# A change to a kernel

A Trainium2 kernel in raw Bass. Each change is traced through the code before it is run; then its result is given, and at the end why.

## The inputs

From the reference program:

~~~python
kernel_name = 'mk_xattn_ffn_d2_seqx_r4_f005d8'
~~~

The reference program's inputs, by name, type and shape:

~~~text
x: float32 [4, 512, 512]
ctx_1024: float32 [4, 512, 256]
L0_xattn_Wq: float32 [512, 2048]
L0_xattn_Wk: float32 [256, 2048]
L0_xattn_Wv: float32 [256, 2048]
L0_xattn_Wo: float32 [2048, 512]
L0_xattn_gq: float32 [128]
L0_xattn_gk: float32 [128]
L0_ffn_SU_ug: float32 [512]
L0_ffn_SU_dp: float32 [2048]
L0_ffn_Wscale_ug: float32 [4096]
L0_ffn_Wscale_dp: float32 [512]
L0_ffn_W_up: float32 [2048, 512]
L0_ffn_W_gate: float32 [2048, 512]
L0_ffn_W_down: float32 [512, 2048]
L1_xattn_in_proj_w: float32 [512, 256]
L1_xattn_conv_w: float32 [512, 4]
L1_xattn_conv_b: float32 [512]
L1_xattn_x_proj_w: float32 [48, 512]
L1_xattn_dt_proj_w: float32 [512, 16]
L1_xattn_dt_proj_b: float32 [512]
L1_xattn_A_log: float32 [512, 16]
L1_xattn_D: float32 [512]
L1_ffn_Wr: float32 [16, 512]
L1_ffn_bias: float32 [16]
L1_ffn_Wg: float32 [16, 512, 256]
L1_ffn_Wu: float32 [16, 512, 256]
L1_ffn_Wd: float32 [16, 256, 512]
L1_ffn_sWg: float32 [512, 256]
L1_ffn_sWu: float32 [512, 256]
L1_ffn_sWd: float32 [256, 512]
~~~

## The kernel

This version passes the check below. Parts that the changes do not touch are left out, as marked.

~~~python
from contextlib import ExitStack
import concourse.bass as bass
from concourse import mybir
F32 = mybir.dt.float32
F32R = mybir.dt.float32r
ALU = mybir.AluOpType
ACT = mybir.ActivationFunctionType
AX_X = mybir.AxisListType.X
P = 128
B = 4
S = 512
TB = S // P
DIM = 512
KD = DIM // P
CD = 256
KC = CD // P
# ... lines 17 to 19 left out
    def __init__(self, eng, sem, base=0):
        self.eng, self.sem, self.base, self.n = eng, sem, base, 0
# ... lines 22 to 39 left out
    def sb(self, name, shape, dt=F32):
        return self.stack.enter_context(self.nc.sbuf_tensor(f"{self.stage}_{name}", shape, dt))
# ... lines 42 to 46 left out
    def ps(self, name, shape, dt=F32):
        return self.stack.enter_context(self.nc.psum_tensor(f"{self.stage}_{name}", shape, dt))
    def sem(self, name):
        self.sems.append(self.nc.alloc_semaphore(f"{self.stage}_{name}"))
        return self.sems[-1]
# ... lines 52 to 56 left out
def split_product(pe, out, lhs, rhs, start, stop):
    (lh, ll), (rh, rl) = lhs, rhs
    pe.matmul(out, lh, rh, start=start, stop=False)
    pe.matmul(out, lh, rl, start=False, stop=False)
    return pe.matmul(out, ll, rh, start=False, stop=stop)
# ... lines 62 to 72 left out
def stage_norm(nc, stage, xs, xT, ident, x=None, ctx=None, ctxT=None, rowsout=None):
    with Scope(nc, stage) as m:
        ident_sb = m.sb("ident", [P, P])
# ... lines 76 to 85 left out
        s_ident = m.sem("ident_in")
# ... lines 87 to 195 left out
def stage_attention(nc, xs, xT, ctxT, Wq, Wk, Wv, Wo, gq, gk, W_gate, W_up, guT, ident):
    D = P
    HP = 2
# ... lines 199 to 202 left out
    scale = D ** -0.5
# ... lines 204 to 210 left out
    with Scope(nc, "att") as m:
        ident_sb = m.sb("ident", [P, P])
# ... lines 213 to 240 left out
        bias = m.sb("bias", [P, TB * HP])
# ... lines 242 to 247 left out
        s_const = m.sem("const_in")
# ... lines 249 to 281 left out
        with m.block() as block:
# ... lines 283 to 325 left out
            def _(pe):
# ... lines 327 to 350 left out
                def turn_k(h, bank):
                    for t in range(TB):
                        tr = pe.transpose(ps_w[bank][:, t * P:(t + 1) * P], kn[:, t, h, :], ident_sb[:, :])
                    tr.then_inc(s_kt, 1)
                def sums_q():
                    for n in range(HP * TB):
                        h, t = divmod(n, TB)
                        mm = pe.matmul(ps_o[:, n:n + 1], qsq[:, h, t * P:(t + 1) * P], ones[:, :], start=True, stop=True)
                    mm.then_inc(s_ss, 1)
                def turn_p(i, b, h, k):
# ... lines 361 to 364 left out
                    for t in range(TB):
                        tr = pe.transpose(ps_pt[(b + n) % 2][:, t, :], probs[:, h * TB + t, k * P:(k + 1) * P], ident_sb[:, :])
                    tr.then_inc(s_pt, 1)
                def turn_ffn(hp, i, b):
                    pe.wait_ge(s_fraw, 16 * (i + 1))
                    pe.wait_ge(s_ptlo, TURNS * i + TB + 1)
                    for k in range(KD):
                        tr = pe.transpose(ps_pt[(b + TB) % 2][:, k, :], fraw[:, k * P:(k + 1) * P], ident_sb[:, :])
                    tr.then_inc(s_pt, 1)
                def pv(i, h):
                    pe.wait_ge(s_ptlo, TURNS * i + (TB + 1) * h + TB + 2)
                    d = slice(h * D, (h + 1) * D)
                    for k in range(TB):
                        mm = split_product(pe, ps_o[:, :], (v[:, 0, k, d], v[:, 1, k, d]),
                                           (pT[:, 0, k, :], pT[:, 1, k, :]), k == 0, k == TB - 1)
                    mm.then_inc(s_pv, 1)
                def project(hp, t, bank):
                    rows = slice(t * P, (t + 1) * P)
                    for h in range(HP):
                        mm = split_product(pe, ps_w[bank][:, :], (oT[:, 0, h, rows], oT[:, 1, h, rows]),
                                           (wo[:, hp % 2, 0, h, :], wo[:, hp % 2, 1, h, :]), h == 0, h == HP - 1)
                    mm.then_inc(s_y, 1)
                pe.wait_ge(s_const, 48)
# ... lines 388 to 408 left out
                def iteration(hp, b, last):
# ... lines 410 to 434 left out
                    turn_p(i, b, 0, 2)
                    turn_p(i, b, 0, 3)
# ... lines 437 to 442 stand in the diff
                    if not last:
                        pe.wait_ge(s_kn, j + 1)
# ... lines 445 to 451 stand in the diff
                        pe.wait_ge(s_qlo, 2 * j + 2)
                        kv(cx, "v", 0, 0, s_v)
# ... lines 454 to 480 left out
            def _(act):
                def copy_k(j, half):
                    act.wait_ge(s_k, 2 * j + half + 1)
                    act.copy(kn[:, 2 * half:2 * half + 2, :, :], ps_w[half][:, :]).then_inc(s_kc, 1)
                def q_parts(j, h):
                    bank = ps_w[(2, 0)[h]]
                    act.wait_ge(s_q, 2 * j + h + 1)
                    act.copy(qT[:, 0, h, :], bank[:, :]).then_inc(s_qhi, 1)
                    act.activation(qsq[:, h, :], bank[:, :], ACT.Square).then_inc(s_qsq, 1)
                def kt_hi(j, h):
                    act.wait_ge(s_kt, 2 * j + h + 1)
                    act.activation(kT[:, 0, h, :], ps_w[1 + h][:, :], ACT.Copy, scale=gain[:, 0:1]).then_inc(s_kthi, 1)
                def v_hi(j, half):
                    act.wait_ge(s_v, 2 * j + half + 1)
                    act.copy(v[:, 0, 2 * half:2 * half + 2, :], ps_w[half][:, :]).then_inc(s_vhi, 1)
                def exp(i, n):
                    act.wait_ge(s_max, 8 * i + n + 1)
                    act.activation(probs[:, n, :], ps_s[n % 2][:, :], ACT.Exp, bias=bias[:, n:n + 1],
                                   scale=rq[:, n:n + 1], accum_out=sums[:, n:n + 1]).then_inc(s_exp, 1)
                def pt_hi(i, b, h, k):
                    n = (TB + 1) * h + k
                    act.wait_ge(s_pt, TURNS * i + n + 1)
                    act.copy(pT[:, 0, k, :], ps_pt[(b + n) % 2][:, :, :]).then_inc(s_pthi, 1)
                def ffn_hi(hp, i, b):
                    act.wait_ge(s_pt, TURNS * i + TB + 1)
                    act.wait_ge(s_fst, 16 * (i + 1))
                    act.copy(fT[:, 0, :, :], ps_pt[(b + TB) % 2][:, :, :]).then_inc(s_fhi, 1)
                def o_hi(i, h):
                    act.wait_ge(s_pv, 2 * i + h + 1)
                    act.copy(oT[:, 0, h, :], ps_o[:, :]).then_inc(s_ohi, 1)
# ... lines 511 to 523 left out
                def iteration(hp, b, last):
# ... lines 525 to 539 left out
                    if not last:
                        q_parts(j, 0)
# ... lines 542 to 552 stand in the diff
                    if not last:
                        v_hi(j, 0)
# ... lines 555 to 560 left out
            def _(pool):
# ... lines 562 to 568 left out
                def newton(own, out, value, guess, work):
                    cur = guess
                    for _ in range(NEWTON):
# ... lines 572 to 575 left out
                        own.mark(pool.tensor_scalar(work, work, -0.5, 1.5, ALU.mult, ALU.add))
# ... lines 577 to 617 left out
            def _(dve):
                def split_w(own, hp, cols):
                    dve.wait_ge(s_raw, 48 * (hp + 1))
                    own.after(dve.tensor_copy(w[:, 0, cols], raw[:, cols]))
                    dve.tensor_tensor(w[:, 1, cols], raw[:, cols], w[:, 0, cols].bitcast(F32),
                                      ALU.subtract).then_inc(s_w, 1)
                KV, Q = slice(NQ, NQ + 2 * NKV), slice(0, NQ)
                def split_wo(own, hp):
                    dve.wait_ge(s_rawo, 16 * (hp + 1))
                    own.after(dve.tensor_copy(wo[:, hp % 2, 0, :, :], raw_o[:, :, :]))
                    dve.tensor_tensor(wo[:, hp % 2, 1, :, :], raw_o[:, :, :], wo[:, hp % 2, 0, :, :].bitcast(F32),
                                      ALU.subtract).then_inc(s_wo, 1)
                def row_max(own, i, n):
                    dve.wait_ge(s_s, 8 * i + n + 1)
                    own.after(dve.tensor_reduce(nmax[:, n:n + 1], ps_s[n % 2][:, :], AX_X, ALU.max, negate=True))
                    dve.tensor_tensor(bias[:, n:n + 1], nmax[:, n:n + 1], rq[:, n:n + 1], ALU.mult).then_inc(s_max, 1)
# ... lines 634 to 655 left out
                def kt_lo(j, h):
                    dve.wait_ge(s_kthi, 2 * j + h + 1)
                    dve.scalar_tensor_tensor(kT[:, 1, h, :], ps_w[1 + h][:, :], gain[:, 0:1],
                                             kT[:, 0, h, :].bitcast(F32), ALU.mult, ALU.subtract).then_inc(s_ktlo, 1)
                def v_lo(j, half):
                    dve.wait_ge(s_vhi, 2 * j + half + 1)
                    rows = slice(2 * half, 2 * half + 2)
                    dve.tensor_tensor(v[:, 1, rows, :], ps_w[half][:, :].rearrange("p (a n) -> p a n", a=2),
                                      v[:, 0, rows, :].bitcast(F32), ALU.subtract).then_inc(s_vlo, 1)
                def sum_q(own, j):
                    dve.wait_ge(s_ss, j + 1)
                    ins = dve.tensor_scalar(qss[:, :], ps_o[:, 0:TB * HP], 1.0 / D, RMS_EPS, ALU.mult, ALU.add)
# ... lines 668 to 670 left out
                def pt_lo(i, b, h, k):
                    dve.wait_ge(s_pthi, 8 * i + 4 * h + k + 1)
                    dve.tensor_tensor(pT[:, 1, k, :], ps_pt[(b + (TB + 1) * h + k) % 2][:, :, :].rearrange("p t n -> p (t n)"),
                                      pT[:, 0, k, :].bitcast(F32), ALU.subtract).then_inc(s_ptlo, 1)
                def ffn_lo(i, b):
                    dve.wait_ge(s_fhi, i + 1)
                    dve.tensor_tensor(fT[:, 1, :, :], ps_pt[(b + TB) % 2][:, :, :], fT[:, 0, :, :].bitcast(F32),
                                      ALU.subtract).then_inc(s_ptlo, 1)
                def o_lo(i, h):
                    dve.wait_ge(s_ohi, 2 * i + h + 1)
                    dve.tensor_tensor(oT[:, 1, h, :], ps_o[:, :], oT[:, 0, h, :].bitcast(F32),
                                      ALU.subtract).then_inc(s_olo, 1)
                def add_y(i, b, t):
                    dve.wait_ge(s_y, 4 * i + t + 1)
                    row = xs[:, b * TB + t, :]
                    dve.tensor_tensor(row, ps_w[(2, 0, 1, 2)[t]][:, :], row, ALU.add).then_inc(s_yadd, 1)
# ... lines 687 to 692 left out
                dve.wait_ge(s_const, 48)
                dve.scalar_tensor_tensor(gain[:, :], gains[:, 0:1], scale, gains[:, 1:2], ALU.mult,
# ... lines 695 to 713 left out
                def iteration(own, hp, b, last):
# ... lines 715 to 737 left out
                        q_lo(j, 0)
                    row_recip(i, 7)
# ... lines 740 to 750 stand in the diff
                    if not last:
                        sum_q(own, j)
# ... lines 753 to 778 left out
STATES = 16
RANK = 16
ET = DIM // P
def stage_prep(nc, xs, uT0, hs, wdT, W_down, Wscale_dp, SU, ctxT, in_proj, conv_w, conv_b, x_proj, dt_proj, dt_bias,
               u_d, delta_d, du_d, bc_d, ident, had):
    INTER = W_down.shape[1]
    NB = INTER // P
    AG = NB // KD
    LEVELS = NB.bit_length() - 1
    assert LEVELS % 2 == 0
    NX = RANK + 2 * STATES
    TAPS = conv_w.shape[1]
    SC = DIM ** -0.5
    with Scope(nc, "prep") as m:
        ident_sb = m.sb("ident", [P, P])
        had_f = m.sb("had_f", [P, P])
        had_r = m.sb("had", [P, P], F32R)
# ... lines 796 to 804 stand in the diff
        dt_raw = m.sb("dt_raw", [P, ET, RANK])
        inT = m.sb("inT", [P, 2, KC, DIM], F32R)
        xT = m.sb("xT", [P, ET, NX])
        dtT = m.sb("dtT", [RANK, DIM])
        taps = m.sb("taps", [P, ET, TAPS])
# ... lines 810 to 816 stand in the diff
        soft = m.sb("soft", [P, ET, S])
        relu = [m.sb(f"relu{i}", [P, ET, S]) for i in range(2)]
        du = m.sb("du", [P, ET, S])
# ... lines 820 to 823 left out
        newton = m.sb("newton", [P, TB])
        rstd = m.sb("rstd", [P, TB])
# ... lines 826 to 839 stand in the diff
        s_t, s_te, s_tl = m.sem("turned"), m.sem("turned_out"), m.sem("turned_lo")
        s_cx = [m.sem(f"cx_in{i}") for i in range(2)]
        s_x, s_conv, s_u, s_dve = m.sem("x"), m.sem("conv"), m.sem("u"), m.sem("dve_steps")
        s_d, s_dbl = m.sem("dbl_made"), m.sem("dbl_copied")
        s_z, s_mag, s_relu = m.sem("z"), m.sem("mag_done"), m.sem("relu_done")
        s_ex, s_soft, s_delta, s_du = m.sem("exp_done"), m.sem("ln_done"), m.sem("delta_done"), m.sem("du_done")
        s_st = [m.sem(f"stored_{n}") for n in ("bc", "delta", "du")]
        s_ust = [m.sem(f"stored_u{i}") for i in range(2)]
        s_rs, s_nrm, s_tr, s_nT = m.sem("rstd_done"), m.sem("normed"), m.sem("transposed"), m.sem("transposed_out")
        s_rot, s_rhi, s_rlo = m.sem("rotated"), m.sem("rotated_hi"), m.sem("rotated_lo")
        with m.block() as block:
# ... lines 851 to 859 stand in the diff
                    sp.dma_start(cx[b % 2][:, :, :, :].bitcast(F32), ctxT[b]).then_inc(s_cx[b % 2], 16)
                def store_u(b):
                    sp.wait_ge(s_u, ET * (b + 1))
                    sp.dma_start(u_d[b], us[b % 2][:, :, :]).then_inc(s_ust[b % 2], 16)
                def store_bc(b):
                    sp.wait_ge(s_dbl, b + 1)
                    sp.dma_start(bc_d[b], dbl[RANK:NX, :]).then_inc(s_st[0], 16)
                def store_delta(b):
                    sp.wait_ge(s_delta, b + 1)
                    sp.dma_start(delta_d[b], relu[b % 2][:, :, :]).then_inc(s_st[1], 16)
                    sp.wait_ge(s_du, b + 1)
                    sp.dma_start(du_d[b], du[:, :, :]).then_inc(s_st[2], 16)
# ... lines 872 to 903 stand in the diff
                store_bc(2)
                store_down(3)
                store_u(3)
                store_delta(2)
                store_bc(3)
                store_delta(3)
                for q in s_st:
                    sp.wait_ge(q, 16 * B)
                for i in range(2):
                    sp.wait_ge(s_ust[i], 16 * B // 2)
                sp.wait_ge(s_wst, 16 * KD)
            @block.tensor
            def _(pe):
                def turn_down(n):
                    k, g = divmod(n, AG)
                    if g == 0:
                        pe.wait_ge(s_ws, k + 1)
                    if n >= 2:
# ... lines 922 to 944 stand in the diff
                    pe.wait_ge(s_u, ET * (b + 1))
                    if b:
                        pe.wait_ge(s_dbl, b)
                    for t in range(ET):
                        mm = pe.matmul(ps_d[0:NX, :], xT[:, t, :], us[b % 2][:, t, :], start=(t == 0), stop=(t == ET - 1))
                    mm.then_inc(s_d, 1)
                def step_size(b, t):
                    n = b * ET + t
                    if t == 0:
# ... lines 954 to 959 stand in the diff
                    pe.wait_ge(s_nrm, t + 1)
                    if t >= 2:
                        pe.wait_ge(s_nT, t - 1)
                    for k in range(KD):
                        tr = pe.transpose(turned[t % 2][:, k * P:(k + 1) * P], normed[t % 2][:, k * P:(k + 1) * P], ident_sb[:, :])
                    tr.then_inc(s_tr, 1)
                def rotate(o):
                    if o == 0:
                        pe.wait_ge(s_hs, 2 * KD)
                    if o < 2:
                        pe.wait_ge(s_nT, TB)
                    else:
                        pe.wait_ge(s_rlo, o - 1)
                    for k in range(KD):
# ... lines 974 to 1046 stand in the diff
                        act.wait_ge(s_st[0], 16 * b)
                        act.wait_ge(s_z, ET * b)
                    act.copy(dbl[:, :], ps_d[0:NX, :]).then_inc(s_dbl, 1)
                def parts(b, t):
                    n = b * ET + t
                    act.wait_ge(s_z, n + 1)
                    if b and t == 0:
                        act.wait_ge(s_soft, b)
                    act.activation(mag[:, t, :], ps_z[n % 2][:, :], ACT.Abs, bias=db[:, t:t + 1]).then_inc(s_mag, 1)
                    if b >= 2 and t == 0:
                        act.wait_ge(s_st[1], 16 * (b - 1))
                        act.wait_ge(s_du, b - 1)
                    act.activation(relu[b % 2][:, t, :], ps_z[n % 2][:, :], ACT.Relu, bias=db[:, t:t + 1]).then_inc(s_relu, 1)
                def softplus(b):
                    act.wait_ge(s_mag, ET * (b + 1))
                    act.activation(mag[:, :, :], mag[:, :, :], ACT.Exp, scale=-1.0).then_inc(s_ex, 1)
# ... lines 1063 to 1069 stand in the diff
                    if t >= 2:
                        act.wait_ge(s_tr, t - 1)
                    act.activation(normed[t % 2][:, :], xs[:, t, :], ACT.Identity, bias=shift[:, t:t + 1],
                                   scale=rstd[:, t:t + 1]).then_inc(s_nrm, 1)
# ... lines 1074 to 1130 stand in the diff
                        for two, op in ((0, ALU.add), (1, ALU.subtract)):
                            pool.tensor_tensor(d_v[:, :, two, :], s_v[:, :, 0, :], s_v[:, :, 1, :], op).then_inc(s_bf, 1)
            @block.vector
            def _(dve):
# ... lines 1135 to 1148 stand in the diff
                        ins = dve.scalar_tensor_tensor(c[:, j:S], x[:, 0:S - j], taps[:, t, i:i + 1], c[:, j:S], ALU.mult, ALU.add)
                        if j < TAPS - 1:
# ... lines 1151 to 1164 stand in the diff
                    own.wait()
                    for t in range(TB):
                        own.mark(dve.bn_aggr(meanvar[:, t, :], stats[:, t, :]))
                    own.wait()
                    own.after(dve.tensor_scalar(var_eps[:, :], meanvar[:, :, 1], LN_EPS, None, ALU.add))
                    newton_rsqrt(dve, own, rstd[:, :], var_eps[:, :], guess[:, :], newton[:, :])
                    dve.scalar_tensor_tensor(shift[:, :], meanvar[:, :, 0], -1.0, rstd[:, :], ALU.mult,
                                             ALU.mult).then_inc(s_rs, 1)
                def rotated_lo(o):
# ... lines 1174 to 1205 stand in the diff
    INTER = SU_dp.shape[0]
    BLOCKS = INTER // P
    ALL = B * BLOCKS
    CHUNK = 4
    UNITS = BLOCKS * ET
    GU, ROWS, RING, BANKS = 3, 3, 4, 2
    DELTAS, DUS = 6, 8
    LAG = CHUNK - 1
    SC = DIM ** -0.5
    assert BLOCKS == STATES
    def unit(q):
        p, k = divmod(q, UNITS)
# ... lines 1218 to 1222 left out
    with Scope(nc, "mix") as m:
        ident_sb = m.sb("ident", [P, P])
# ... lines 1225 to 1237 left out
        work = [m.sb(f"work{i}", [P, DIM]) for i in range(2)]
# ... lines 1239 to 1241 left out
        wd = [m.sb(f"wd{i}", [P, CHUNK, DIM]) for i in range(2)]
        sil = [m.sb(f"sil{i}", [P, S]) for i in range(2)]
        hT = [m.sb(f"hT{i}", [P, CHUNK, S]) for i in range(2)]
        delta = [m.sb(f"delta{i}", [P, S]) for i in range(DELTAS)]
        du = [m.sb(f"du{i}", [P, S]) for i in range(DUS)]
# ... lines 1247 to 1249 left out
        ps_g = [m.ps(f"gate{i}", [P, S]) for i in range(2)]
        ps_u = m.ps("up", [P, S])
        ps_y = m.ps("down", [P, DIM])
        state = [m.ps(f"state{i}", [P, S]) for i in range(BANKS)]
        spare = [m.ps(f"spare{i}", [P, DIM]) for i in range(2)]
        s_const = m.sem("const_in")
# ... lines 1256 to 1260 left out
        s_delta = [m.sem(f"delta_in{i}") for i in range(DELTAS)]
        s_du = [m.sem(f"du_in{i}") for i in range(DUS)]
        s_u = [m.sem(f"u_in{i}") for i in range(2)]
# ... lines 1264 to 1269 left out
        s_rot, s_rhi, s_rlo = m.sem("rotated"), m.sem("rotated_hi"), m.sem("rotated_lo")
        s_skip, s_yd = m.sem("skipped"), m.sem("skip_added")
        s_z, s_gat, s_gt, s_res = m.sem("z_done"), m.sem("gated"), m.sem("gated_turned"), m.sem("res_done")
        with m.block() as block:
            @block.sync
            def _(sp):
# ... lines 1276 to 1283 left out
                def load_rows(g):
                    b, n = divmod(g, STATES)
# ... lines 1286 to 1384 left out
                def turn(b, t):
                    pe.wait_ge(s_nrm, TB * (b - 1) + t + 1)
                    if t >= 2:
                        pe.wait_ge(s_nT, TB * (b - 1) + t - 1)
                    elif b >= 2:
                        pe.wait_ge(s_rlo, KD * (b - 1))
                        if b >= 3:
                            pe.wait_ge(s_res, TB * (b - 2))
                    for k in range(KD):
                        tr = pe.transpose(spare[t % 2][:, k * P:(k + 1) * P], work[t % 2][:, k * P:(k + 1) * P], ident_sb[:, :])
                    tr.then_inc(s_tr, 1)
                def rotate(b, o):
                    if o < 2:
                        pe.wait_ge(s_nT, TB * b)
                    else:
                        pe.wait_ge(s_rlo, KD * (b - 1) + o - 1)
                    for k in range(KD):
                        g = 0 if hadamard_sign(k, o) > 0 else 1
                        mm = pe.matmul(spare[o % 2][:, :], hs[:, g, k, :], normT[:, k, :], start=(k == 0), stop=(k == KD - 1))
                    mm.then_inc(s_rot, 1)
# ... lines 1405 to 1476 left out
                def norm(b, t):
                    if t == 0:
                        act.wait_ge(s_rs, b)
                    if t >= 2:
                        act.wait_ge(s_tr, TB * (b - 1) + t - 1)
                    elif b >= 2:
                        act.wait_ge(s_yd, ET * (b - 2) + t + 3)
                    act.activation(work[t % 2][:, :], xs[:, b * TB + t, :], ACT.Identity, bias=shift[:, t:t + 1],
                                   scale=rstd[:, t:t + 1]).then_inc(s_nrm, 1)
# ... lines 1486 to 1491 left out
                def rotated(b, o):
                    act.wait_ge(s_rot, KD * (b - 1) + o + 1)
                    if b >= 2:
                        act.wait_ge(s_up, BLOCKS * (b - 1))
                    act.activation(uT[b % 2][:, 0, o, :], spare[o % 2][:, :], ACT.Copy, scale=SC).then_inc(s_rhi, 1)
# ... lines 1497 to 1669 left out
                def rotated_lo(b, o):
                    dve.wait_ge(s_rhi, KD * (b - 1) + o + 1)
                    dve.scalar_tensor_tensor(uT[b % 2][:, 1, o, :], spare[o % 2][:, :], SC,
                                             uT[b % 2][:, 0, o, :].bitcast(F32), ALU.mult, ALU.subtract).then_inc(s_rlo, 1)
# ... lines 1674 to 1741 left out
def stage_shared_router(nc, xs, x, xT, gate_w, up_w, down_w, Wr, bias, ident, iota, before, token, plan):
    N = B * TB
# ... lines 1744 to 1752 left out
        ident_sb = m.sb("ident", [P, P])
        iota_sb = m.sb("iota", [P, P])
        before_sb = m.sb("before", [P, P])
        ones = m.sb("ones", [P, P])
        token_sb = m.sb("token", [P, N])
        bias_sb = m.sb("bias", [P, EXPERTS])
# ... lines 1759 to 1792 left out
        pair = m.ps("pair", [P, 2, N, EXPERTS])
# ... lines 1794 to 1800 left out
        s_in = m.sem("in")
        s_t, s_whi, s_wlo, s_l = m.sem("turned"), m.sem("w_hi"), m.sem("w_lo"), m.sem("logits_done")
        s_st = m.sem("stored")
# ... lines 1804 to 1808 left out
        s_g, s_u, s_silu, s_lift = m.sem("gate_made"), m.sem("up_made"), m.sem("silu_done"), m.sem("up_copied")
# ... lines 1810 to 2036 left out
        ident_sb = m.sb("ident", [P, P])
# ... lines 2038 to 2042 left out
        xT = [m.sb(f"xT{i}", [P, 2, KD, P], F32R) for i in range(2)]
# ... lines 2044 to 2046 left out
        ps_x = [m.ps(f"x{i}", [P, KD, P]) for i in range(2)]
# ... lines 2048 to 2062 left out
        s_st = m.sem("stored")
# ... lines 2064 to 2237 left out
        s_first, s_sum, s_st = m.sem("first_added"), m.sem("summed"), m.sem("stored")
# ... lines 2239 to 2280 left out
    u_d, delta_d, du_d = (scratch(n, (B, P, ET, S)) for n in ("u_d", "delta_d", "du_d"))
# ... lines 2282 to 2331 left out
~~~

## The check

Each version is built for the chip and then run in the instruction-level simulator with its race detector on. The run must end, and the outputs must be finite and agree with the reference within bounds. A version can fail by a data race, a semaphore race, a deadlock, NaN or inf, wrong values, a read of memory that it has not written, or a refusal by the build. The simulator fills memory that was never written with NaN and refuses most reads of bytes that still belong to an earlier tile. The race detector takes semaphore waits and drains, with what follows from them, as order. Queue order serves between TensorE's matmuls and transposes, except in the row-tile case below; on another engine it does not order a compute instruction's write after an earlier compute instruction's read, whatever the distance. It also counts as data races, when nothing orders them, two engines on one PSUM bank and 32-partition quadrant, reads included; two matmuls from different row tiles of one tiling mode into one bank and quadrant; and two Pool instructions in which different Q7 cores both read or both write the same 16 partitions, the cores being counted from each operand's start partition. A wait on an engine's compute instruction covers its earlier compute instructions. Most reads of SBUF or PSUM bytes last written under another tensor's name are refused, padding included.

## Change 1, to the kernel above

~~~diff
--- before.py
+++ after.py
@@ -437,6 +437,7 @@
                     if not last:
                         pe.wait_ge(s_kc, 2 * j + 1)
                         queries(1, 0)
+                    turn_ffn(hp, i, b)
                     pe.wait_ge(s_vlo, 2 * i + 2)
                     pe.wait_ge(s_olo, 2 * i + 2)
                     pv(i, 0)
@@ -445,7 +446,6 @@
                         turn_k(0, 1)
                         pe.wait_ge(s_qlo, 2 * j + 1)
                         turn_k(1, 2)
-                    turn_ffn(hp, i, b)
                     turn_p(i, b, 1, 0)
                     turn_p(i, b, 1, 1)
                     if not last:
@@ -542,11 +542,11 @@
                     exp(i, 7)
                     if not last:
                         q_parts(j, 1)
+                    ffn_hi(hp, i, b)
                     o_hi(i, 0)
                     if not last:
                         kt_hi(j, 0)
                         kt_hi(j, 1)
-                    ffn_hi(hp, i, b)
                     for k in range(TB):
                         pt_hi(i, b, 1, k)
                     o_hi(i, 1)
@@ -740,11 +740,11 @@
                     if not last:
                         scale_k(j)
                         q_lo(j, 1)
+                    ffn_lo(i, b)
                     o_lo(i, 0)
                     if not last:
                         kt_lo(j, 0)
                         kt_lo(j, 1)
-                    ffn_lo(i, b)
                     pt_lo(i, b, 1, 0)
                     pt_lo(i, b, 1, 1)
                     pt_lo(i, b, 1, 2)
@@ -796,9 +796,8 @@
         su = m.sb("su", [P, KD])
         dscale = m.sb("dscale", [P, KD])
         dsc = m.sb("dsc", [P, KD])
-        wraw = [m.sb(f"wraw{i}", [P, INTER]) for i in range(2)]
-        dT = [m.sb(f"dT{i}", [P, 2, DIM], F32R) for i in range(2)]
-        fly = [m.sb(f"fly{i}", [P, INTER]) for i in range(2)]
+        wraw = [m.sb(f"wraw{k}", [P, INTER]) for k in range(KD)]
+        dT = m.sb("dT", [P, 2, 2, DIM], F32R)
         half = m.sb("half", [P, INTER])
         in_raw = m.sb("in_raw", [P, ET, CD])
         x_raw = m.sb("x_raw", [NX, DIM])
@@ -810,7 +809,7 @@
         cb = m.sb("conv_b", [P, ET])
         db = m.sb("dt_b", [P, ET])
         cx = [m.sb(f"cx{i}", [P, 2, KC, S], F32R) for i in range(2)]
-        conv = [m.sb(f"conv{i}", [P, S]) for i in range(2)]
+        conv = [m.sb(f"conv{i}", [P, S]) for i in range(3)]
         us = [m.sb(f"u{i}", [P, ET, S]) for i in range(2)]
         dbl = m.sb("dbl", [NX, S])
         mag = m.sb("mag", [P, ET, S])
@@ -826,14 +825,13 @@
         shift = m.sb("shift", [P, TB])
         normed = [m.sb(f"normed{i}", [P, DIM]) for i in range(2)]
         normT = wraw[0][:, :].rearrange("p (k n) -> p k n", k=KD)
-        ps_x = [m.ps(f"x{i}", [P, S]) for i in range(2)]
+        ps_x = [m.ps(f"x{i}", [P, S]) for i in range(3)]
         ps_d = m.ps("dbl_ps", [P, S])
         ps_z = [m.ps(f"z{i}", [P, S]) for i in range(2)]
         turned = [m.ps(f"turned{i}", [P, DIM]) for i in range(2)]
-        rot = m.ps("rot", [P, DIM])
-        s_const, s_in = m.sem("const_in"), m.sem("weights_in")
+        s_dsin, s_ident, s_hin, s_su, s_in = (m.sem(f"{n}_in") for n in ("dscale", "ident", "had", "su", "weights"))
         s_had, s_hs, s_dsc = m.sem("had_rounded"), m.sem("had_signed"), m.sem("dscale_done")
-        s_wraw = [m.sem(f"wraw_in{i}") for i in range(2)]
+        s_wraw = [m.sem(f"wraw_in{k}") for k in range(KD)]
         s_ws, s_dt, s_dhi, s_dlo = m.sem("w_scaled"), m.sem("down_turned"), m.sem("down_hi"), m.sem("down_lo")
         s_dr, s_dout, s_bf = m.sem("down_rotated"), m.sem("down_out"), m.sem("butterflies")
         s_wst = m.sem("down_stored")
@@ -851,9 +849,7 @@
             @block.sync
             def _(sp):
                 def load_down(k):
-                    if k >= 2:
-                        sp.wait_ge(s_dt, AG * (k - 1))
-                    sp.dma_start(wraw[k % 2][:, :], W_down[k * P:(k + 1) * P, :]).then_inc(s_wraw[k % 2], 16)
+                    sp.dma_start(wraw[k][:, :], W_down[k * P:(k + 1) * P, :]).then_inc(s_wraw[k], 16)
                 def load_ctx(b):
                     if b >= 2:
                         sp.wait_ge(s_x, ET * (b - 1))
@@ -872,32 +868,32 @@
                 def store_down(k):
                     sp.wait_ge(s_bf, 2 * LEVELS * (k + 1))
                     sp.dma_start(wdT[:, :, k * P:(k + 1) * P],
-                                 fly[k % 2][:, :].rearrange("p (a n) -> p a n", n=P)).then_inc(s_wst, 16)
-                sp.dma_start(dscale[:, :], Wscale_dp.rearrange("(k p) -> p k", p=P), allow_slow_non_contiguous=True).then_inc(s_const, 16)
+                                 wraw[k][:, :].rearrange("p (a n) -> p a n", n=P)).then_inc(s_wst, 16)
+                sp.dma_start(dscale[:, :], Wscale_dp.rearrange("(k p) -> p k", p=P), allow_slow_non_contiguous=True).then_inc(s_dsin, 16)
                 load_down(0)
-                sp.dma_start(ident_sb[:, :], ident).then_inc(s_const, 16)
-                sp.dma_start(had_f[:, :], had).then_inc(s_const, 16)
+                sp.dma_start(ident_sb[:, :], ident).then_inc(s_ident, 16)
+                sp.dma_start(had_f[:, :], had).then_inc(s_hin, 16)
+                load_down(1)
                 sp.dma_start(in_raw[:, :, :], in_proj.rearrange("(t p) d -> p t d", p=P)).then_inc(s_in, 16)
                 sp.dma_start(x_raw[:, :], x_proj).then_inc(s_in, 16)
                 sp.dma_start(dt_raw[:, :, :], dt_proj.rearrange("(t p) r -> p t r", p=P)).then_inc(s_in, 16)
-                load_ctx(0)
+                load_down(2)
                 sp.dma_start(taps[:, :, :], conv_w.rearrange("(t p) r -> p t r", p=P)).then_inc(s_in, 16)
                 sp.dma_start(cb[:, :], conv_b.rearrange("(t p) -> p t", p=P), allow_slow_non_contiguous=True).then_inc(s_in, 16)
                 sp.dma_start(db[:, :], dt_bias.rearrange("(t p) -> p t", p=P), allow_slow_non_contiguous=True).then_inc(s_in, 16)
-                sp.dma_start(su[:, :], SU.rearrange("(k p) -> p k", p=P), allow_slow_non_contiguous=True).then_inc(s_const, 16)
-                load_down(1)
+                load_down(3)
+                load_ctx(0)
+                sp.dma_start(su[:, :], SU.rearrange("(k p) -> p k", p=P), allow_slow_non_contiguous=True).then_inc(s_su, 16)
                 load_ctx(1)
-                load_down(2)
-                load_down(3)
                 store_down(0)
+                load_ctx(2)
                 store_u(0)
-                load_ctx(2)
                 store_bc(0)
                 store_down(1)
+                load_ctx(3)
                 store_u(1)
                 store_delta(0)
                 store_bc(1)
-                load_ctx(3)
                 store_down(2)
                 store_u(2)
                 store_delta(1)
@@ -922,23 +918,23 @@
                         pe.wait_ge(s_dlo, n - 1)
                     for i in range(KD):
                         a = g * KD + i
-                        tr = pe.transpose(turned[n % 2][:, i * P:(i + 1) * P], wraw[k % 2][:, a * P:(a + 1) * P], ident_sb[:, :])
+                        tr = pe.transpose(turned[n % 2][:, i * P:(i + 1) * P], wraw[k][:, a * P:(a + 1) * P], ident_sb[:, :])
                     tr.then_inc(s_dt, 1)
                 def rotate_down(n):
                     pe.wait_ge(s_dlo, n + 1)
-                    if n:
-                        pe.wait_ge(s_dout, n)
-                    pe.matmul(rot[:, :], had_r[:, :], dT[n % 2][:, 0, :], start=True, stop=False)
-                    pe.matmul(rot[:, :], had_r[:, :], dT[n % 2][:, 1, :], start=False, stop=True).then_inc(s_dr, 1)
-                def channels(b, t):
-                    n = b * ET + t
+                    if n >= 2:
+                        pe.wait_ge(s_dout, n - 1)
+                    pe.matmul(ps_z[n % 2][:, :], had_r[:, :], dT[:, n % 2, 0, :], start=True, stop=False)
+                    pe.matmul(ps_z[n % 2][:, :], had_r[:, :], dT[:, n % 2, 1, :], start=False, stop=True).then_inc(s_dr, 1)
+                def channels(n):
+                    b, t = divmod(n, ET)
                     if t == 0:
                         pe.wait_ge(s_cx[b % 2], 16 * (b // 2 + 1))
-                    if n >= 2:
-                        pe.wait_ge(s_conv, n - 1)
+                    if n >= 3:
+                        pe.wait_ge(s_conv, n - 2)
                     cols = slice(t * P, (t + 1) * P)
                     for k in range(KC):
-                        mm = split_product(pe, ps_x[n % 2][:, :], (inT[:, 0, k, cols], inT[:, 1, k, cols]),
+                        mm = split_product(pe, ps_x[n % 3][:, :], (inT[:, 0, k, cols], inT[:, 1, k, cols]),
                                            (cx[b % 2][:, 0, k, :], cx[b % 2][:, 1, k, :]), k == 0, k == KC - 1)
                     mm.then_inc(s_x, 1)
                 def low_rank(b):
@@ -954,6 +950,8 @@
                         pe.wait_ge(s_dbl, b + 1)
                     if n >= 2:
                         pe.wait_ge(s_relu, n - 1)
+                    else:
+                        pe.wait_ge(s_dout, KD * AG)
                     pe.matmul(ps_z[n % 2][:, :], dtT[:, t * P:(t + 1) * P], dbl[0:RANK, :], start=True,
                               stop=True).then_inc(s_z, 1)
                 def turn(t):
@@ -974,73 +972,72 @@
                         g = 0 if hadamard_sign(k, o) > 0 else 1
                         mm = pe.matmul(turned[o % 2][:, :], hs[:, g, k, :], normT[:, k, :], start=(k == 0), stop=(k == KD - 1))
                     mm.then_inc(s_rot, 1)
-                pe.wait_ge(s_const, 64)
+                pe.wait_ge(s_ident, 16)
+                turn_down(0)
+                turn_down(1)
                 pe.wait_ge(s_had, 1)
-                turn_down(0)
-                pe.wait_ge(s_in, 16 * 6)
-                for k in range(KC):
-                    if k:
-                        pe.wait_ge(s_tl, k)
-                    for t in range(ET):
-                        tr = pe.transpose(ps_d[:, t * P:(t + 1) * P], in_raw[:, t, k * P:(k + 1) * P], ident_sb[:, :])
-                    tr.then_inc(s_t, 1)
-                turn_down(1)
-                rotate_down(0)
-                pe.wait_ge(s_tl, KC)
-                for t in range(ET):
-                    tr = pe.transpose(ps_d[:, t * NX:(t + 1) * NX], x_raw[:, t * P:(t + 1) * P], ident_sb[0:NX, 0:NX])
-                tr.then_inc(s_t, 1)
-                channels(0, 0)
-                pe.wait_ge(s_te, KC + 1)
-                for t in range(ET):
-                    tr = pe.transpose(ps_d[0:RANK, t * P:(t + 1) * P], dt_raw[:, t, :], ident_sb[:, :])
-                tr.then_inc(s_t, 1)
+                for n in range(KD * AG):
+                    rotate_down(n)
+                    if n + 2 < KD * AG:
+                        turn_down(n + 2)
+                    if n == 5:
+                        pe.wait_ge(s_in, 16 * 6)
+                        for t in range(ET):
+                            tr = pe.transpose(ps_d[:, t * P:(t + 1) * P], in_raw[:, t, 0:P], ident_sb[:, :])
+                        tr.then_inc(s_t, 1)
+                    if n == 7:
+                        pe.wait_ge(s_tl, 1)
+                        for t in range(ET):
+                            tr = pe.transpose(ps_d[:, t * P:(t + 1) * P], in_raw[:, t, P:2 * P], ident_sb[:, :])
+                        tr.then_inc(s_t, 1)
+                    if n == 9:
+                        pe.wait_ge(s_tl, KC)
+                        for t in range(ET):
+                            tr = pe.transpose(ps_d[:, t * NX:(t + 1) * NX], x_raw[:, t * P:(t + 1) * P], ident_sb[0:NX, 0:NX])
+                        tr.then_inc(s_t, 1)
+                    if n == 11:
+                        pe.wait_ge(s_te, KC + 1)
+                        for t in range(ET):
+                            tr = pe.transpose(ps_d[0:RANK, t * P:(t + 1) * P], dt_raw[:, t, :], ident_sb[:, :])
+                        tr.then_inc(s_t, 1)
+                    if n >= KD * AG - 3:
+                        channels(n - (KD * AG - 3))
                 pe.wait_ge(s_te, KC + 2)
-                for r in range(B + 1):
-                    if r:
-                        low_rank(r - 1)
-                    for t in range(ET):
-                        n = 2 * (ET * r + t)
-                        if r < 2:
-                            if n + 2 < KD * AG:
-                                turn_down(n + 2)
-                            rotate_down(n + 1)
-                        if r < B and r + t:
-                            channels(r, t)
-                        if r < 2 and n + 3 < KD * AG:
-                            turn_down(n + 3)
-                            rotate_down(n + 2)
-                        if r:
-                            step_size(r - 1, t)
-                        if r == 2:
-                            turn(t)
-                        if r == 3:
-                            rotate(t)
+                for s in range(B * ET + 4):
+                    b, t = divmod(s - ET, ET)
+                    if s + 3 < B * ET:
+                        channels(s + 3)
+                    if b >= 0:
+                        if t == 0:
+                            low_rank(b)
+                        if t == 1:
+                            step_size(b, 0)
+                            step_size(b, 1)
+                        if t == 2:
+                            step_size(b, 2)
+                            step_size(b, 3)
+                    if s < TB:
+                        turn(s)
+                    if 8 <= s < 8 + KD:
+                        rotate(s - 8)
             @block.scalar
             def _(act):
-                def scale_down(k):
-                    if k == 0:
-                        act.wait_ge(s_dsc, 1)
-                    act.wait_ge(s_wraw[k % 2], 16 * (k // 2 + 1))
-                    act.activation(wraw[k % 2][:, :], wraw[k % 2][:, :], ACT.Copy, scale=dsc[:, k:k + 1]).then_inc(s_ws, 1)
                 def down_hi(n):
                     act.wait_ge(s_dt, n + 1)
                     if n >= 2:
                         act.wait_ge(s_dr, n - 1)
-                    act.copy(dT[n % 2][:, 0, :], turned[n % 2][:, :]).then_inc(s_dhi, 1)
+                    act.copy(dT[:, n % 2, 0, :], turned[n % 2][:, :]).then_inc(s_dhi, 1)
                 def down_out(n):
                     k, g = divmod(n, AG)
                     act.wait_ge(s_dr, n + 1)
-                    if k >= 2 and g == 0:
-                        act.wait_ge(s_wst, 16 * (k - 1))
-                    act.copy(fly[k % 2][:, g * DIM:(g + 1) * DIM], rot[:, :]).then_inc(s_dout, 1)
+                    act.copy(wraw[k][:, g * DIM:(g + 1) * DIM], ps_z[n % 2][:, :]).then_inc(s_dout, 1)
                 def u(b, t):
                     n = b * ET + t
                     act.wait_ge(s_conv, n + 1)
                     if b >= 2 and t == 0:
                         act.wait_ge(s_ust[b % 2], 16 * (b // 2))
                         act.wait_ge(s_du, b - 1)
-                    act.activation(us[b % 2][:, t, :], conv[n % 2][:, :], ACT.Silu, bias=cb[:, t:t + 1]).then_inc(s_u, 1)
+                    act.activation(us[b % 2][:, t, :], conv[n % 3][:, :], ACT.Silu, bias=cb[:, t:t + 1]).then_inc(s_u, 1)
                 def low_rank(b):
                     act.wait_ge(s_d, b + 1)
                     if b:
@@ -1063,7 +1060,11 @@
                     act.wait_ge(s_ex, b + 1)
                     if b:
                         act.wait_ge(s_delta, b)
-                    act.activation(soft[:, :, :], mag[:, :, :], ACT.Ln, bias=1.0).then_inc(s_soft, 1)
+                    if b < B - 1:
+                        act.activation(soft[:, :, :], mag[:, :, :], ACT.Ln, bias=1.0).then_inc(s_soft, 1)
+                    else:
+                        for t in range(ET):
+                            act.activation(soft[:, t, :], mag[:, t, :], ACT.Ln, bias=1.0).then_inc(s_soft, 1)
                 def norm(t):
                     if t == 0:
                         act.wait_ge(s_rs, 1)
@@ -1074,57 +1075,57 @@
                 def norm_out(t):
                     act.wait_ge(s_tr, t + 1)
                     if t == 0:
-                        act.wait_ge(s_dt, KD * AG)
+                        act.wait_ge(s_wst, 16)
                     act.copy(normT[:, :, t * P:(t + 1) * P],
                              turned[t % 2][:, :].rearrange("p (k n) -> p k n", k=KD)).then_inc(s_nT, 1)
                 def rotated(o):
                     act.wait_ge(s_rot, o + 1)
                     act.activation(uT0[:, 0, o, :], turned[o % 2][:, :], ACT.Copy, scale=SC).then_inc(s_rhi, 1)
-                scale_down(0)
                 down_hi(0)
-                act.wait_ge(s_in, 16 * 6)
-                for k in range(KC):
-                    act.wait_ge(s_t, k + 1)
-                    act.copy(inT[:, 0, k, :], ps_d[:, :]).then_inc(s_te, 1)
                 down_hi(1)
-                down_out(0)
-                act.wait_ge(s_t, KC + 1)
-                act.copy(xT[:, :, :], ps_d[:, 0:ET * NX].rearrange("p (t n) -> p t n", t=ET)).then_inc(s_te, 1)
-                act.wait_ge(s_t, KC + 2)
-                act.copy(dtT[:, :], ps_d[0:RANK, :]).then_inc(s_te, 1)
-                scale_down(1)
-                for r in range(B + 1):
-                    if r:
-                        low_rank(r - 1)
-                    for t in range(ET):
-                        n = 2 * (ET * r + t)
-                        if r < 2:
-                            if n + 2 < KD * AG:
-                                down_hi(n + 2)
-                            down_out(n + 1)
-                        if n == 4 or n == 8:
-                            scale_down(n // 4 + 1)
-                        if r < B:
-                            u(r, t)
-                        if r < 2 and n + 3 < KD * AG:
-                            down_hi(n + 3)
-                            down_out(n + 2)
-                        if r:
-                            parts(r - 1, t)
-                        if r == 2:
-                            norm(t)
-                            norm_out(t)
-                        if r == 3:
-                            rotated(t)
-                    if r:
-                        softplus(r - 1)
+                for n in range(KD * AG):
+                    down_out(n)
+                    if n + 2 < KD * AG:
+                        down_hi(n + 2)
+                    if n == 5:
+                        act.wait_ge(s_t, 1)
+                        act.copy(inT[:, 0, 0, :], ps_d[:, :]).then_inc(s_te, 1)
+                    if n == 7:
+                        act.wait_ge(s_t, 2)
+                        act.copy(inT[:, 0, 1, :], ps_d[:, :]).then_inc(s_te, 1)
+                    if n == 9:
+                        act.wait_ge(s_t, KC + 1)
+                        act.copy(xT[:, :, :], ps_d[:, 0:ET * NX].rearrange("p (t n) -> p t n", t=ET)).then_inc(s_te, 1)
+                    if n == 11:
+                        act.wait_ge(s_t, KC + 2)
+                        act.copy(dtT[:, :], ps_d[0:RANK, :]).then_inc(s_te, 1)
+                for s in range(B * ET + 4):
+                    b, t = divmod(s - ET, ET)
+                    if s < TB:
+                        norm(s)
+                    if s < B * ET:
+                        u(s // ET, s % ET)
+                    if 1 <= s <= TB:
+                        norm_out(s - 1)
+                    if b >= 0:
+                        if t == 1:
+                            low_rank(b)
+                        if t == 2:
+                            parts(b, 0)
+                            parts(b, 1)
+                        if t == 3:
+                            parts(b, 2)
+                            parts(b, 3)
+                            softplus(b)
+                    if 9 <= s < 9 + KD:
+                        rotated(s - 9)
             @block.gpsimd
             def _(pool):
                 for k in range(KD):
                     pool.wait_ge(s_dout, AG * (k + 1))
                     for level in range(LEVELS):
                         width = P << level
-                        pair = (fly[k % 2], half) if level % 2 == 0 else (half, fly[k % 2])
+                        pair = (wraw[k], half) if level % 2 == 0 else (half, wraw[k])
                         s_v, d_v = (x[:, :].rearrange("p (g two w) -> p g two w", two=2, w=width) for x in pair)
                         if k + level:
                             pool.wait_ge(s_bf, 2 * (LEVELS * k + level))
@@ -1135,14 +1136,14 @@
                 own = Steps(dve, s_dve)
                 def down_lo(n):
                     dve.wait_ge(s_dhi, n + 1)
-                    dve.tensor_tensor(dT[n % 2][:, 1, :], turned[n % 2][:, :], dT[n % 2][:, 0, :].bitcast(F32),
+                    dve.tensor_tensor(dT[:, n % 2, 1, :], turned[n % 2][:, :], dT[:, n % 2, 0, :].bitcast(F32),
                                       ALU.subtract).then_inc(s_dlo, 1)
                 def convolve(b, t):
                     n = b * ET + t
                     dve.wait_ge(s_x, n + 1)
-                    if n >= 2:
-                        dve.wait_ge(s_u, n - 1)
-                    c, x = conv[n % 2], ps_x[n % 2]
+                    if n >= 3:
+                        dve.wait_ge(s_u, n - 2)
+                    c, x = conv[n % 3], ps_x[n % 3]
                     own.after(dve.tensor_scalar(c[:, :], x[:, :], taps[:, t, TAPS - 1:TAPS], None, ALU.mult))
                     for j in range(1, TAPS):
                         i = TAPS - 1 - j
@@ -1151,14 +1152,20 @@
                             own.after(ins)
                     ins.then_inc(s_conv, 1)
                 def step_sizes(b):
-                    dve.wait_ge(s_relu, ET * (b + 1))
-                    dve.wait_ge(s_soft, b + 1)
+                    delta = relu[b % 2]
                     if b:
                         dve.wait_ge(s_st[2], 16 * b)
-                    delta = relu[b % 2]
-                    dve.tensor_tensor(delta[:, :, :], delta[:, :, :], soft[:, :, :], ALU.add).then_inc(s_delta, 1)
-                    dve.wait_ge(s_delta, b + 1)
-                    dve.tensor_tensor(du[:, :, :], delta[:, :, :], us[b % 2][:, :, :], ALU.mult).then_inc(s_du, 1)
+                    if b < B - 1:
+                        dve.wait_ge(s_soft, b + 1)
+                        dve.tensor_tensor(delta[:, :, :], delta[:, :, :], soft[:, :, :], ALU.add).then_inc(s_delta, 1)
+                        dve.wait_ge(s_delta, b + 1)
+                        dve.tensor_tensor(du[:, :, :], delta[:, :, :], us[b % 2][:, :, :], ALU.mult).then_inc(s_du, 1)
+                    else:
+                        for t in range(ET):
+                            dve.wait_ge(s_soft, b + t + 1)
+                            dve.tensor_tensor(delta[:, t, :], delta[:, t, :], soft[:, t, :], ALU.add).then_inc(s_delta, 1)
+                            dve.wait_ge(s_delta, b + t + 1)
+                            dve.tensor_tensor(du[:, t, :], delta[:, t, :], us[b % 2][:, t, :], ALU.mult).then_inc(s_du, 1)
                 def spread():
                     for t in range(TB):
                         own.mark(dve.bn_stats(stats[:, t, :], xs[:, t, :]))
@@ -1174,32 +1181,41 @@
                     dve.wait_ge(s_rhi, o + 1)
                     dve.scalar_tensor_tensor(uT0[:, 1, o, :], turned[o % 2][:, :], SC, uT0[:, 0, o, :].bitcast(F32),
                                              ALU.mult, ALU.subtract).then_inc(s_rlo, 1)
+                def scale_down(k):
+                    dve.wait_ge(s_wraw[k], 16)
+                    dve.tensor_scalar(wraw[k][:, :], wraw[k][:, :], dsc[:, k:k + 1], None, ALU.mult).then_inc(s_ws, 1)
+                dve.wait_ge(s_dsin, 16)
+                dve.tensor_scalar(dsc[:, :], dscale[:, :], INTER ** -0.5, None, ALU.mult).then_inc(s_dsc, 1)
+                dve.wait_ge(s_dsc, 1)
+                scale_down(0)
+                dve.wait_ge(s_hin, 16)
+                dve.tensor_copy(had_r[:, :], had_f[:, :]).then_inc(s_had, 1)
+                for n in range(KD * AG):
+                    down_lo(n)
+                    if n == 0:
+                        scale_down(1)
+                    if n == 4:
+                        scale_down(2)
+                    if n == 7:
+                        dve.wait_ge(s_te, 1)
+                        dve.tensor_tensor(inT[:, 1, 0, :], ps_d[:, :], inT[:, 0, 0, :].bitcast(F32), ALU.subtract).then_inc(s_tl, 1)
+                    if n == 8:
+                        scale_down(3)
+                    if n == 9:
+                        dve.wait_ge(s_te, 2)
+                        dve.tensor_tensor(inT[:, 1, 1, :], ps_d[:, :], inT[:, 0, 1, :].bitcast(F32), ALU.subtract).then_inc(s_tl, 1)
                 spread()
-                dve.wait_ge(s_const, 64)
-                dve.tensor_scalar(dsc[:, :], dscale[:, :], INTER ** -0.5, None, ALU.mult).then_inc(s_dsc, 1)
-                dve.tensor_copy(had_r[:, :], had_f[:, :]).then_inc(s_had, 1)
+                dve.wait_ge(s_su, 16)
                 for k in range(KD):
                     dve.tensor_scalar(hs[:, 0, k, :], had_f[:, :], su[:, k:k + 1], None, ALU.mult).then_inc(s_hs, 1)
                     dve.tensor_scalar(hs[:, 1, k, :], had_f[:, :], su[:, k:k + 1], -1.0, ALU.mult, ALU.mult).then_inc(s_hs, 1)
-                down_lo(0)
-                for k in range(KC):
-                    dve.wait_ge(s_te, k + 1)
-                    dve.tensor_tensor(inT[:, 1, k, :], ps_d[:, :], inT[:, 0, k, :].bitcast(F32), ALU.subtract).then_inc(s_tl, 1)
-                dve.wait_ge(s_in, 16 * 6)
-                down_lo(1)
-                for r in range(B + 1):
-                    for t in range(ET):
-                        n = 2 * (ET * r + t)
-                        if r < 2 and n + 2 < KD * AG:
-                            down_lo(n + 2)
-                        if r < B:
-                            convolve(r, t)
-                        if r < 2 and n + 3 < KD * AG:
-                            down_lo(n + 3)
-                        if r >= 2 and t == 0:
-                            step_sizes(r - 2)
-                        if r == 3:
-                            rotated_lo(t)
+                for s in range(B * ET):
+                    convolve(s // ET, s % ET)
+                    if s >= 9 and s % ET == 1:
+                        step_sizes((s - 9) // ET)
+                    if 9 <= s < 9 + KD:
+                        rotated_lo(s - 9)
+                step_sizes(B - 2)
                 step_sizes(B - 1)
 EXPERTS = 16
 def stage_mix(nc, xs, uT0, hs, guT, wdT, Wscale_ug, SU_dp, A_log, skip, u_d, delta_d, du_d, bc_d, ident):
~~~

### Trace

1. Hunks in order.
- Attention PE: `turn_ffn` moves ahead of `pv(i, 0)` (`ps_pt`, `s_pt`).
- Attention ACT and DVE: `ffn_hi` and `ffn_lo` move ahead of `o_hi(i, 0)` and `o_lo(i, 0)` (`fT`, `s_fhi`, `s_ptlo`).
- Prep buffers: four `wraw`, no `fly`, one `dT`, three `conv`, three `ps_x`, no `rot`; `s_const` is split and there are four `s_wraw`.
- Prep SP: `load_down` loses its wait, `store_down` reads `wraw[k]`, loads and stores are reordered.
- Prep PE: `rotate_down` goes to `ps_z`, `channels` goes modulo 3, the schedule is rewritten.
- Prep ACT: `scale_down` leaves, `down_out` writes `wraw[k]`, the last `softplus` is split in four, and `norm_out` waits on `s_wst`.
- Prep Pool: butterflies run between `wraw[k]` and `half`.
- Prep DVE: `scale_down` arrives, `convolve` goes modulo 3, the last `step_sizes` is split in four, the schedule is rewritten.

2. Attention: can the earlier `turn_ffn` starve? It waits `s_ptlo >= TURNS * i + TB + 1`, and `pv(i, 0)` waits for one more. `pv(i, 0)` needs four `pt_lo` of head 0, so the counts carry an offset of 2 and `turn_ffn` needs the third `pt_lo`, the last reader of bank `(b + 4) % 2`. The initial increments are in lines left out. All four head-0 turns still precede `turn_ffn`. ACT meets `q_parts(j, 1)` first, whose `queries(1, 0)` stands before `turn_ffn` on PE. DVE runs `ffn_lo` in the same place among the `s_ptlo` increments, after the head-0 `pt_lo` and before `pt_lo(i, b, 1, 0)`. The SP lines for `s_fraw` and `s_fst` are left out; nothing printed makes a cycle.

3. Sizes. `BLOCKS == STATES` gives INTER = 2048, so NB = 16, AG = 4, LEVELS = 4 and 16 groups. Two `wraw` plus two `fly` become four `wraw`; `dT` keeps its total; `conv` adds 2 KiB per partition. PSUM is 3 + 1 + 2 + 2 = 8 banks, which is the whole of it, as the Trainium skill's PSUM page gives 8 banks per partition.

4. Is in-place use of `wraw[k]` ordered? DVE scales it after `s_wraw[k] >= 16` and PE waits `s_ws >= k + 1`. For group n, four transposes read columns `g * 512` to `g * 512 + 511`. `down_out(n)` overwrites just those columns after `s_dr >= n + 1`; that matmul waited `s_dlo >= n + 1`, hence `s_dhi`, hence `s_dt`. Pool waits `s_dout >= 4(k + 1)`, and `store_down` waits `s_bf >= 8(k + 1)`. Closed.

5. Does the weight loop stall? DVE does `dsc`, `scale_down(0)`, `had_r`, then `down_lo(0)`; PE needs `s_ws` 1 and then `s_had` 1. Trip n = 0: `rotate_down(0)` waits `s_dlo` 1, then `turn_down(2)` waits `s_dlo` 1. ACT does `down_out(0)`, then `down_hi(2)` with `s_dr >= 1`. `turn_down(4)`, in trip 2, needs `scale_down(1)`, which follows `down_lo(0)`. `turn_down(8)`, in trip 6, needs `scale_down(2)`, after `down_lo(4)`. `turn_down(12)`, in trip 10, needs the one after `down_lo(8)`. `ps_d` passes from `in_raw` half 0 (trip 5, DVE subtraction at 7), to half 1 (`s_tl` 1, trip 7, subtraction at 9), to `x_raw` (`s_tl` 2), to `dt_raw` (`s_te` 3). Last trip: `rotate_down(15)` and `channels(2)`. No stall.

6. Are the small weights ordered where DVE lost `s_in`? `convolve` reads `taps` after `s_x`, which PE increments after its own `pe.wait_ge(s_in, 16 * 6)`. ACT's `cb` and `db` follow through `s_conv` and `s_z`. `su` has `s_su`, `had_f` has `s_hin`, `dscale` has `s_dsin`.

7. Can `act.wait_ge(s_wst, 16)` be met by pieces of two stores? `store_down(1)` follows `store_bc(0)`, which waits `s_dbl >= 1`. That comes from ACT `low_rank(0)` at s = 5, after `norm_out(0)` at s = 1. Only store 0 can have counted, so `normT` over `wraw[0]` is ordered.

8. `ps_z` changes use: `step_size` for n < 2 waits `s_dout >= 16`, so every rotated group is copied out. `turned` is taken by `turn(0)` after `s_nrm`, which follows `s_rs`, which DVE gives after waiting in its last `down_lo`; the wait on a DVE instruction covers its earlier ones. Closed.

9. Main loop, middle trips. At s = 8, `u(2, 0)` waits `s_du >= 1`. DVE gives it in `step_sizes(0)` at s = 9, after `convolve` 9, which needs `s_x` 10 (PE at s = 6) and `s_u` 7 (already 8); `s_soft` 1 came from ACT at s = 7. At s = 12, `u(3, 0)` needs `s_du` 2; `convolve` 13 needs `s_u` 11, already 12. `rotated_lo(0)` at s = 9 needs ACT `rotated(0)` at s = 9, fed by PE at s = 8. `load_ctx(3)` sits behind `store_bc(0)` and `store_down(1)`, both free of `channels(12)`. No cycle.

10. Last batch, b = 3. After `step_sizes(2)`, `s_delta` = 3 and `s_du` = 3. The new branch does, for each t:
`dve.tensor_tensor(delta[:, t, :], ..., ALU.add).then_inc(s_delta, 1)` and
`dve.tensor_tensor(du[:, t, :], ...).then_inc(s_du, 1)`.
Thus `s_delta` becomes 4, 5, 6, 7 for t = 0 to 3, and `s_du` does the same. DVE's own waits `b + t + 1` = 4 to 7 match, and `s_soft` goes 4 to 7 in step.

11. Who reads those buffers? `store_delta` is unchanged: `sp.wait_ge(s_delta, b + 1)`, then a DMA of `relu[b % 2][:, :, :]`; `sp.wait_ge(s_du, b + 1)`, then a DMA of `du[:, :, :]`. For b = 3 both waits ask for 4, which is t = 0 alone. The DMAs read all ET = 4 slices while DVE still has slices 1, 2 and 3 to write. Does anything else hold SP back? Before it come `store_delta(2)` and `store_bc(3)`; the latter waits `s_dbl >= 4`, an ACT increment made before `softplus(3)`. The waits after the DMAs, on `s_st`, come too late. Nothing orders `delta[:, 1, :]` before the read of `relu[1]`, nor `du[:, 1, :]` before the read of `du`.

12. Could the DMA be ordered before the later writes instead? DVE's only store wait in that call is `s_st[2] >= 16 * 3`, met by the first three stores. Neither direction has an edge. By the old code, one whole-tile add made `b + 1` the right count; now it covers one slice of four.

13. Weighing: steps 2 to 9 leave no printed fault before the tail of prep. Steps 10 to 12 give an unordered DVE write against a DMA read, in SBUF, on every schedule. Old or half-updated slices may also reach `delta_d[3]` and `du_d[3]` as wrong values, but the detector meets the overlap first. The forecast is a data race at the last `store_delta`.

Verdict before the run: it fails with a data race (chance of passing: 3 in 100).

### Result

The version deadlocked.

~~~text
DeadlockException: Deadlock detected!
simulate(): machine quiescent with 9 timeline(s) still parked — deadlock:
  Core 0: DVE waits for ACT, ACT waits for DVE.
  The program has branches, so an instruction said to be still to come may never run.
  Core 0: DVE is stuck at I-7061 (TensorScalarPtr, kernel.py:1182): prep_rotated_hi (Sem148) is 3 and must be >= 4. ACT I-6724 (Activation, kernel.py:1083) would add 1, but comes 1 instruction after I-6722, where ACT is stuck.
  Core 0: ACT is stuck at I-6722 (Activation, kernel.py:1040): prep_du_done (Sem137) is 1 and must be >= 2. DVE I-7075 (TensorTensor, kernel.py:1162) would add 1, but comes 8 instructions after I-7061, where DVE is stuck; 5 more instructions would add to it.
  Core 0: SP is stuck at I-6134 (DMACopy, kernel.py:865): prep_delta_done (Sem136) is 1 and must be >= 2. DVE I-7073 (TensorTensor, kernel.py:1160) would add 1, but comes 7 instructions after I-7061, where DVE is stuck; 5 more instructions would add to it.
  Core 0: PE is stuck at I-6520 (EventSemaphore, just before kernel.py:955): prep_dbl_copied (Sem130) is 2 and must be >= 3. ACT I-6730 (TensorCopy, kernel.py:1046) would add 1, but comes 4 instructions after I-6722, where ACT is stuck; 1 more instruction would add to it.
  Core 0: PL is stuck at I-7130 
~~~

## Trying a fix

DVE waits for `prep_rotated_hi` 4, ACT for `prep_du_done` 2. At s = 12 DVE does `convolve` 12, then `rotated_lo(3)`, which needs ACT's `rotated(3)`. ACT issues that at s = 12 too, but behind `u(3, 0)`, whose `act.wait_ge(s_du, b - 1)` asks for 2. `step_sizes(1)` gives it at s = 13, behind `rotated_lo(3)`: a cycle that step 9 missed. SP and PE are stuck behind it; the PL line is cut. The new line `if 9 <= s < 9 + KD:` on DVE sets it off. A repair must put `step_sizes(1)` before `rotated_lo(3)`; one trip of delay for `rotated_lo` does, and leaves ACT, PE and the convolutions alone. Steps 10 to 12 hold: `store_delta(3)` waits for one slice of four, so its counts need `b + ET`.

~~~diff
--- before.py
+++ after.py
@@ -862,7 +862,8 @@
                     sp.dma_start(bc_d[b], dbl[RANK:NX, :]).then_inc(s_st[0], 16)
                 def store_delta(b):
-                    sp.wait_ge(s_delta, b + 1)
+                    done = b + 1 if b < B - 1 else b + ET
+                    sp.wait_ge(s_delta, done)
                     sp.dma_start(delta_d[b], relu[b % 2][:, :, :]).then_inc(s_st[1], 16)
-                    sp.wait_ge(s_du, b + 1)
+                    sp.wait_ge(s_du, done)
                     sp.dma_start(du_d[b], du[:, :, :]).then_inc(s_st[2], 16)
                 def store_down(k):
@@ -1214,6 +1215,6 @@
                     if s >= 9 and s % ET == 1:
                         step_sizes((s - 9) // ET)
-                    if 9 <= s < 9 + KD:
-                        rotated_lo(s - 9)
+                    if 10 <= s < 10 + KD:
+                        rotated_lo(s - 10)
                 step_sizes(B - 2)
                 step_sizes(B - 1)
~~~

`rotated_lo(3)` now follows `step_sizes(1)` at s = 13, so `s_du` reaches 2 and frees `u(3, 0)`. PE's `rotate(2)` and `rotate(3)` need `s_rlo` 1 and 2, given at s = 10 and 11 from ACT's trips 9 and 10, so no new cycle appears. The last store waits for 7, which both counters reach. The remaining risk is a semaphore race or data race that the deadlock hid, in the reordered stores or the attention stage. Chance of passing: 85 in 100.

The patched version passed the check.

The run confirms that the patched version ends and passes; it was not run on a chip. The patch cures the cycle. "A repair must put `step_sizes(1)` before `rotated_lo(3)`" is too strong: ACT's `rotated(3)` ahead of `u(3, 0)` would break it too. `rotated_lo` comes one trip later, and `store_delta(3)` now waits for all four slices. No run had the old counts without the cycle, so that they had to change rests on the code alone.

## Why change 1 failed

A wait must not stand on its queue ahead of work that the other engine needs before it can give the awaited increment. Before the change DVE kept this rule by order: in round r = 3 at t = 0 it called `step_sizes(1)` before `rotated_lo(0)`, so ACT's `u(3, 0)` was freed before DVE asked for any rotated part.

A chip would hang too (not run): the Trainium skill's TensorE page gives ScalarE and VectorE strict FIFO queues, and its page on hangs names unsatisfiable semaphore waits as a cause.

The trace in hindsight. Step 9 went wrong. It noted "at s = 12, `u(3, 0)` needs `s_du` 2", checked `convolve` 13 and then tested `rotated_lo(0)` at s = 9 only, closing with "No cycle". One trip of `if 9 <= s < 9 + KD:` was made to stand for all four. Both queues had to be written out at s = 12 and 13.

Step 13 then wrongly said that steps 2 to 9 leave no printed fault before the tail of prep, and so wrongly forecast a data race: the run stops in the main loop, before `step_sizes(B - 1)`.

The race of steps 10 to 12 does follow from the code, since `store_delta(3)` waits for 4 while DVE counts to 7, but no run shows it. The patched version does not have it: both waits of that store ask for `b + ET`, which is 7.

To carry over. When hand-written per-engine schedules are rewritten, write out both queues for each trip in which a conditional call shares the trip with a cross-engine wait, the last trip of its range included. Follow each wait to the trip that gives its increment, and check that the waits do not form a cycle, each standing ahead of the increment that the next one needs.
